# A change to a kernel

A Trainium2 kernel in Tile for eight cores. Each change is traced through the code before it is run; then its result is given, and at the end why.

## The inputs

From the reference program:

~~~python
kernel_name = 'mk_perceiver_d1_seqx_r4_b5f8c8'
~~~

The reference program's inputs, by name, type and shape, before any split over the cores:

~~~text
x: bfloat16 [64, 32, 256]
ctx_768: bfloat16 [64, 257, 192]
L0_xattn_Wq: bfloat16 [256, 256]
L0_xattn_bq: bfloat16 [256]
L0_xattn_Wk: bfloat16 [192, 256]
L0_xattn_bk: bfloat16 [256]
L0_xattn_Wv: bfloat16 [192, 256]
L0_xattn_bv: bfloat16 [256]
L0_xattn_Wo: bfloat16 [256, 256]
L0_xattn_bo: bfloat16 [256]
L0_attn_W: bfloat16 [256, 256]
L0_attn_proj: bfloat16 [256]
L0_attn_concat_w: bfloat16 [256, 512]
L0_attn_concat_b: bfloat16 [256]
L0_ffn_Wg: bfloat16 [8, 256]
L0_ffn_W1: bfloat16 [8, 1024, 256]
L0_ffn_b1: bfloat16 [8, 1024]
L0_ffn_Wo: bfloat16 [256, 512]
L0_ffn_bo: bfloat16 [256]
~~~

## The kernel

This version passes the check below.

~~~python
import ml_dtypes
import numpy as np
import concourse.bass as bass
import concourse.tile as tile
from concourse import mybir
F32 = mybir.dt.float32
BF = mybir.dt.bfloat16
U32 = mybir.dt.uint32
I32 = mybir.dt.int32
AF = mybir.ActivationFunctionType
OP = mybir.AluOpType
EN = mybir.EngineType
GROUPS = [list(range(8))]
NEG = -1e30
def input_shard_spec():
    ax = ("core_a", "core_b", "hbm")
    return {
        "x": (ax, None, None),
        "ctx_768": (ax, None, None),
        "L0_ffn_W1": (ax, None, None),
        "L0_ffn_b1": (ax, None),
        "L0_ffn_Wo": (ax, None),
        "L0_attn_concat_w": (ax, None),
    }
def _table():
    b = np.zeros((128, 408), np.float32)
    p = np.arange(128)
    def tt(i):
        return 8 * ((i // 8) % 8) + 2 * ((i % 8) // 2) + i // 64
    b[:, 0:128] = np.eye(128)
    b[:, 128:136] = np.where(p[:, None] // 16 == np.arange(8)[None, :], 0.25, 0.0)
    pn = ((p % 32) // 2) * 8 + (p // 32) * 2 + p % 2
    b[p, 136 + pn] = 1.0
    t, al = tt(p), p % 2
    b[:, 264:392] = np.where((t[None, :] < t[:, None]) & (al[None, :] == al[:, None]), 0.0, NEG)
    b[:, 392:396] = np.where((p[:, None] // 16) % 4 == np.arange(4)[None, :], 0.25, 0.0)
    b[:, 396:404] = np.arange(8)[None, :]
    b[:, 404] = -0.5
    b[:, 405] = 1.0
    return b.astype(ml_dtypes.bfloat16)
def kernel(tc, ins, outs):
    nc = tc.nc
    x, ctxd = ins["x"], ins["ctx_768"]
    out = outs[0]
    V, S, T, P, SY = nc.vector, nc.scalar, nc.tensor, nc.gpsimd, nc.sync
    btd = nc.inline_tensor(_table(), name="btab")
    with tc.sbuf_pool(name="sb", bufs=1) as sb, tc.sbuf_pool(name="wk", bufs=3) as wk, tc.psum_pool(name="ps", bufs=1) as pp:
        cnt = {"tp": 0, "mm": 0}
        def tp(i=None):
            if i is None:
                i = cnt["tp"] % 2
                cnt["tp"] += 1
            return pp.tile([128, 1024], BF, tag=f"tp{i}", name="tp")
        def mm(i=None):
            if i is None:
                i = cnt["mm"] % 2
                cnt["mm"] += 1
            return pp.tile([128, 512], F32, tag=f"mm{i}", name="mm")
        def big():
            return pp.tile([128, 2, 512], F32, tag="S", name="S", bufs=2)
        warm = sb.tile([1, 8], F32, name="warm")
        V.memset(warm[:], 0.0)
        S.activation(warm[:], warm[:], AF.Exp)
        xn = sb.tile([128, 2, 256], BF, name="xn")
        for h in range(2):
            SY.dma_start(out=xn[:, h], in_=x[:, :, :].rearrange("(b s) q c -> s b q c", s=2)[h])
        idb = sb.tile([128, 408], BF, name="idb")
        SY.dma_start(out=idb[:], in_=btd[:, :])
        ident = idb[:, 0:128]
        ind8 = idb[:, 128:136]
        perm = idb[:, 136:264]
        cmask = idb[:, 264:392]
        onec = idb[:, 405:406]
        rows = sb.tile([4, 128], BF, name="rows")
        rows2 = sb.tile([4, 128], BF, name="rows2")
        for i, (rt, nm) in enumerate([(rows, "L0_xattn_bq"), (rows, "L0_xattn_bk")]):
            P.dma_start(out=rt[2 * (i % 2):2 * (i % 2) + 2, :], in_=ins[nm][:].rearrange("(a b) -> a b", b=128))
        ctx = sb.tile([128, 8, 384], BF, name="ctx")
        def load_ctx(h):
            SY.dma_start(out=ctx[:, 4 * h:4 * h + 4],
                         in_=ctxd[:, 0:256, :].rearrange("(b s) (p k) c -> s p b (k c)", k=2, s=2)[h])
        wq = sb.tile([128, 2, 256], BF, name="wq")
        S.dma_start(out=wq[:], in_=ins["L0_xattn_Wq"][:, :].rearrange("(k p) n -> p k n", p=128))
        load_ctx(0)
        wkv1 = sb.tile([128, 2, 2, 256], BF, name="wkv1")
        wkv2 = sb.tile([128, 2, 256], BF, name="wkv2")
        def load_kv(i, nm):
            w = ins[nm][:, :]
            S.dma_start(out=wkv1[:, i], in_=bass.AP(w.tensor, w.offset, [[256, 128], [64 * 256, 2], [1, 256]]))
        load_kv(0, "L0_xattn_Wk")
        ctail = sb.tile([8, 192], BF, name="ctail")
        P.dma_start(out=ctail[:], in_=ctxd[:, 256, :])
        w1n = sb.tile([128, 2, 4, 256], BF, name="w1n")
        SY.dma_start(out=w1n[:], in_=ins["L0_ffn_W1"][0, :, :].rearrange("(a p h) d -> p a h d", a=2, h=4))
        load_kv(1, "L0_xattn_Wv")
        b1n = sb.tile([128, 2, 4], BF, name="b1n")
        P.dma_start(out=b1n[:], in_=ins["L0_ffn_b1"][0, :].rearrange("(a p h) -> p a h", a=2, h=4))
        wos = sb.tile([32, 512], BF, name="wos")
        S.dma_start(out=wos[:], in_=ins["L0_ffn_Wo"][:, :])
        cws = sb.tile([32, 512], BF, name="cws")
        S.dma_start(out=cws[:], in_=ins["L0_attn_concat_w"][:, :])
        load_ctx(1)
        for i, (rt, nm) in enumerate([(rows2, "L0_xattn_bv"), (rows2, "L0_attn_proj")]):
            P.dma_start(out=rt[2 * (i % 2):2 * (i % 2) + 2, :], in_=ins[nm][:].rearrange("(a b) -> a b", b=128))
        wg = sb.tile([8, 256], BF, name="wg")
        P.dma_start(out=wg[:], in_=ins["L0_ffn_Wg"][:, :])
        wox = sb.tile([128, 2, 256], BF, name="wox")
        SY.dma_start(out=wox[:], in_=ins["L0_xattn_Wo"][:, :].rearrange("(k p) n -> p k n", p=128))
        brow = sb.tile([128, 3, 256], BF, name="brow")
        wat = sb.tile([128, 2, 256], BF, name="wat")
        def load_brow(i, nm):
            SY.dma_start(out=brow[:, i], in_=ins[nm][:].rearrange("(o n) -> o n", o=1).to_broadcast([128, 256]))
        load_brow(0, "L0_xattn_bo")
        SY.dma_start(out=wat[:], in_=ins["L0_attn_W"][:, :].rearrange("(k p) n -> p k n", p=128))
        load_brow(1, "L0_ffn_bo")
        load_brow(2, "L0_attn_concat_b")
        ft = sb.tile([128, 13], F32, name="ft")
        iota8 = ft[:, 4:12]
        mhalf = ft[:, 12:13]
        def layernorm(src, dst, n):
            st = wk.tile([128, 2, 6], F32, name="st")
            mv = wk.tile([128, 2, 2], F32, name="mv")
            rs = wk.tile([128, 2, 1], F32, name="rs")
            for i in range(n):
                V.bn_stats(st[:, i], src[:, i])
                V.bn_aggr(mv[:, i], st[:, i])
            V.tensor_scalar(mv[:, 0:n, 1:2], mv[:, 0:n, 1:2], 1e-5, None, OP.add)
            P.tensor_tensor(rs[:, 0:n], mv[:, 0:n, 1:2], mhalf.unsqueeze(1).to_broadcast([128, n, 1]), OP.pow)
            for i in range(n):
                V.tensor_scalar(dst[:, i], src[:, i], mv[:, i, 0:1], rs[:, i, 0:1], OP.subtract, OP.mult)
        cols = sb.tile([128, 8], F32, name="cols")
        xl = sb.tile([128, 2, 256], BF, name="xl")
        xlT = sb.tile([128, 2, 256], BF, name="xlT")
        qT = sb.tile([128, 2, 256], BF, name="qT")
        qbd = sb.tile([128, 2, 4, 256], BF, name="qbd")
        def queries():
            V.tensor_copy(ft[:], idb[:, 392:405])
            layernorm(xn, xl, 2)
            t = tp()
            T.transpose(t[:, 0:4], rows[:, :], ident[0:4, 0:4])
            V.tensor_copy(cols[:, 0:4], t[:, 0:4])
            t1 = tp()
            for s in range(2):
                for k in range(2):
                    T.transpose(t1[:, k * 256 + s * 128:k * 256 + s * 128 + 128], xl[:, s, k * 128:k * 128 + 128], ident)
            V.tensor_copy(xlT[:].rearrange("p a b -> p (a b)"), t1[:, 0:512])
            for f in range(2):
                m = mm()
                for k in range(2):
                    T.matmul(m[:, 0:256], wq[:, k, f * 128:f * 128 + 128], xlT[:, k, :], start=(k == 0), stop=(k == 1))
                S.activation(qT[:, f], m[:, 0:256], AF.Identity, bias=cols[:, f:f + 1])
        def spread(i):
            V.tensor_copy(wkv2[0:64, i], wkv1[64:128, i, 1])
            V.tensor_copy(wkv2[64:128, i], wkv1[0:64, i, 0])
        def query_blocks():
            for h in range(4):
                V.tensor_scalar(qbd[:, :, h, :], qT[:], ft[:, h:h + 1], None, OP.mult)
        cT1 = sb.tile([128, 2, 8, 128], BF, name="cT1")
        cT2 = sb.tile([128, 8, 128], BF, name="cT2")
        kT = sb.tile([128, 2, 2, 8, 128], BF, name="kT")
        vv = sb.tile([128, 8, 2, 16, 17], BF, name="vv")
        P.memset(vv[:, :, :, :, 16:17], 1.0)
        pT = sb.tile([128, 8, 2, 2, 2, 4, 32], BF, name="pT")
        rall = sb.tile([128, 2, 256], BF, name="rall")
        ys = [sb.tile([128, 256], BF, name=f"ys{s}") for s in range(2)]
        den = sb.tile([128, 2, 16], F32, name="den")
        def keys(s):
            b0 = 4 * s
            t = tp()
            for k in range(2):
                for b in range(4):
                    T.transpose(t[:, k * 512 + b * 128:k * 512 + b * 128 + 128], ctx[:, b0 + b, k * 256:k * 256 + 128], ident)
            V.tensor_copy(cT1[:, :, b0:b0 + 4, :], t[:].rearrange("p (k b n) -> p k b n", k=2, b=4))
            t = tp()
            for b in range(4):
                T.transpose(t[:, b * 128:b * 128 + 128], ctx[:, b0 + b, 128:256], ident)
            V.tensor_copy(cT2[:, b0:b0 + 4, :], t[:, 0:512].rearrange("p (b n) -> p b n", b=4))
        def key_proj(s):
            b0 = 4 * s
            for f in range(2):
                ms = big()
                for k in range(2):
                    T.matmul(ms[:, k], wkv1[:, 0, k, f * 128:f * 128 + 128], cT1[:, k, b0:b0 + 4, :], start=True, stop=False)
                for k in range(2):
                    T.matmul(ms[:, k], wkv2[64 * k:64 * k + 64, 0, f * 128:f * 128 + 128], cT2[64 * k:64 * k + 64, b0:b0 + 4, :], start=False, stop=True)
                S.activation(kT[:, f, :, b0:b0 + 4, :], ms[:].rearrange("p k (b n) -> p k b n", b=4), AF.Identity, bias=cols[:, 2 + f:3 + f])
        def scores(b):
            sc = big()
            for k in range(2):
                for f in range(2):
                    for g in range(2):
                        T.matmul(sc[:, g, (2 * k + f) * 128:(2 * k + f) * 128 + 128],
                                 kT[64 * g:64 * g + 64, f, k, b, :],
                                 qbd[64 * g:64 * g + 64, f, :, b * 32:b * 32 + 32], start=True, stop=True)
            S.activation(pT[:, b].rearrange("p a b c d e -> p a (b c d e)"), sc[:], AF.Exp)
        def values(b):
            ms = [mm(), mm()]
            for k in range(2):
                for j in range(2):
                    T.matmul(ms[k][:, j * 256:j * 256 + 256], cT1[:, k, b + j, :], wkv1[:, 1, k, :], start=True, stop=False)
                    T.matmul(ms[k][:, j * 256:j * 256 + 256], cT2[64 * k:64 * k + 64, b + j, :], wkv2[64 * k:64 * k + 64, 1, :], start=False, stop=True)
            for k in range(2):
                V.tensor_copy(vv[:, b:b + 2, k, :, 0:16], ms[k][:].rearrange("p (b h d) -> p b h d", b=2, h=16))
        part = [[sb.tile([128, 16, 16], dt, name=f"{nm}{s}") for nm, dt in (("otl", F32), ("oo", BF))] for s in range(2)]
        def attend(s):
            b0 = 4 * s
            otl, oo = part[s]
            mt = mm()
            T.matmul(mt[:, 0:256], ct1[:, b0:b0 + 4, :], wkv1[:, 1, 0, :], start=True, stop=False)
            T.matmul(mt[:, 0:256], ct2[:, b0:b0 + 4, :], wkv2[0:64, 1, :], start=False, stop=True)
            V.tensor_tensor(otl[:], mt[:, 0:256].rearrange("p (h d) -> p h d", h=16), ptl[:, s].unsqueeze(2).to_broadcast([128, 16, 16]), OP.mult)
            mo = mm()
            for h in range(16):
                f, g, hh = h // 8, (h // 4) % 2, h % 4
                for k in range(2):
                    for b in range(4):
                        T.matmul(mo[32 * b:32 * b + 32, h * 17:h * 17 + 17], pT[:, b0 + b, g, k, f, hh, :], vv[:, b0 + b, k, h, :],
                                 start=(k == 0), stop=(k == 1), tile_position=(0, 32 * b))
            mo3 = mo[:, 0:272].rearrange("p (h d) -> p h d", h=16)
            V.tensor_tensor(den[:, s], mo3[:, :, 16], ptl[:, s], OP.add)
            rden = wk.tile([128, 16], F32, name="rden")
            V.reciprocal(rden[:], den[:, s])
            V.tensor_tensor(otl[:], otl[:], mo3[:, :, 0:16], OP.add)
            V.tensor_tensor(oo[:], otl[:], rden[:].unsqueeze(2).to_broadcast([128, 16, 16]), OP.mult)
        def project(s):
            otl, oo = part[s]
            t = tp()
            for f in range(2):
                T.transpose(t[:, f * 128:f * 128 + 128], oo[:, 8 * f:8 * f + 8, :], ident)
            oT = wk.tile([128, 2, 16, 4, 2], BF, name="oT")
            for f in range(2):
                V.tensor_scalar(oT[:, f], t[:, f * 128:f * 128 + 128].rearrange("p (b s a) -> p s b a", b=4, a=2), cols[:, 4 + f:5 + f], None, OP.add)
            my = mm()
            for f in range(2):
                T.matmul(my[:, 0:256], oT[:, f], wox[:, f, :], start=(f == 0), stop=False)
            T.matmul(my[:, 0:256], perm, xn[:, s], start=False, stop=True)
            V.tensor_tensor(ys[s][:], my[:, 0:256], brow[:, 0, :], OP.add)
        pack = sb.tile([128, 2304], BF, name="pack")
        w1m = sb.tile([128, 2, 4, 256], BF, name="w1m")
        wall = sb.tile([128, 8, 2304], BF, name="wall")
        def w1_shift():
            for a in range(2):
                for h in range(4):
                    V.tensor_scalar(w1m[:, a, h], w1n[:, a, h], w1n[:, a, h, 255:256], None, OP.subtract)
            V.tensor_copy(w1m[:, :, :, 255], b1n[:])
        def w1_flip(k):
            t = tp()
            for a in range(2):
                for h in range(4):
                    T.transpose(t[:, a * 512 + h * 128:a * 512 + h * 128 + 128], w1m[:, a, h, k * 128:k * 128 + 128], ident)
            V.tensor_copy(pack[:, k * 1024:k * 1024 + 1024], t[:])
        def small_flip():
            t = tp()
            for c in range(4):
                T.transpose(t[:, c * 32:c * 32 + 32], cws[:, c * 128:c * 128 + 128], ident[0:32, 0:32])
            for h in range(4):
                T.transpose(t[:, 128 + h * 32:160 + h * 32], wos[:].rearrange("d (p h) -> d h p", h=4)[:, h, :], ident[0:32, 0:32])
            V.tensor_copy(pack[:, 2048:2304], t[:, 0:256])
        def send_weights():
            with tc.collective(replica_groups=GROUPS, shared_outs=[wall[:]], sems=1, stream="w") as cc:
                cc.remote_dma_broadcast_einops(wall[:], pack[:], remote_sem=cc.sems[0], repeat="R p f -> S p R f")
                cc.wait_inc(cc.sems[0], 16, acquire=[wall[:]])
        ct1 = sb.tile([128, 8, 32], BF, name="ct1")
        ct2 = sb.tile([64, 8, 32], BF, name="ct2")
        ktl = sb.tile([128, 2, 8], BF, name="ktl")
        prod = sb.tile([128, 2, 8, 32], BF, name="prod")
        ptl = sb.tile([128, 2, 16], F32, name="ptl")
        def tail_keys():
            t2 = tp()
            T.transpose(t2[:, 0:8], ctail[:, 0:128], ident[0:8, 0:8])
            T.transpose(t2[0:64, 8:16], ctail[:, 128:192], ident[0:8, 0:8])
            for dst, src in ((ct1[:], t2[:, 0:8]), (ct2[:], t2[0:64, 8:16])):
                n = dst.shape[0]
                V.tensor_copy(dst.rearrange("p (s b) q -> p s b q", s=2),
                              src.rearrange("p (b s) -> p s b", s=2).unsqueeze(3).to_broadcast([n, 2, 4, 32]))
            m = mm()
            for f in range(2):
                T.matmul(m[:, f * 8:f * 8 + 8], wkv1[:, 0, 0, f * 128:f * 128 + 128], ct1[:, :, 0], start=True, stop=False)
                T.matmul(m[:, f * 8:f * 8 + 8], wkv2[0:64, 0, f * 128:f * 128 + 128], ct2[:, :, 0], start=False, stop=True)
            for f in range(2):
                V.tensor_scalar(ktl[:, f], m[:, f * 8:f * 8 + 8], cols[:, 2 + f:3 + f], None, OP.add)
            for f in range(2):
                V.tensor_tensor(prod[:, f], qT[:, f].rearrange("p (b q) -> p b q", q=32),
                                ktl[:, f].unsqueeze(2).to_broadcast([128, 8, 32]), OP.mult)
        def tail_scores():
            m = mm()
            for s in range(2):
                for f in range(2):
                    T.matmul(m[:, s * 16 + f * 8:s * 16 + f * 8 + 8], prod[:, f, 4 * s:4 * s + 4, :], ind8, start=True, stop=True)
            S.activation(ptl[:].rearrange("p s h -> p (s h)"), m[:, 0:32], AF.Exp)
        prep = sb.tile([128, 2, 128], BF, name="prep")
        wgm = sb.tile([8, 256], BF, name="wgm")
        wgT = sb.tile([128, 2, 8], BF, name="wgT")
        def small_prep():
            V.tensor_scalar(wgm[:], wg[:], wg[:, 255:256], None, OP.subtract)
            V.memset(wgm[:, 255:256], 0.0)
            t = tp()
            T.transpose(t[:, 16:20], rows2[:, :], ident[0:4, 0:4])
            for k in range(2):
                T.transpose(t[:, k * 8:k * 8 + 8], wgm[:, k * 128:k * 128 + 128], ident[0:8, 0:8])
            V.tensor_copy(cols[:, 4:8], t[:, 16:20])
            V.tensor_copy(wgT[:].rearrange("p a b -> p (a b)"), t[:, 0:16])
            V.tensor_copy(prep[:], cols[:, 6:8].unsqueeze(2).to_broadcast([128, 2, 128]))
        with tc.manual_schedule(engines={EN.PE, EN.DVE, EN.Activation, EN.Pool}):
            queries()
            keys(0)
            spread(0)
            query_blocks()
            key_proj(0)
            tail_keys()
            scores(0)
            w1_shift()
            tail_scores()
            w1_flip(0)
            scores(1)
            w1_flip(1)
            small_flip()
            send_weights()
            spread(1)
            scores(2)
            values(0)
            scores(3)
            keys(1)
            key_proj(1)
            values(2)
            small_prep()
            scores(4)
            attend(0)
            scores(5)
            values(4)
            scores(6)
            project(0)
            scores(7)
            values(6)
            attend(1)
            project(1)
        okf = wk.tile([128, 32], F32, name="okf")
        oks = wk.tile([128, 32], F32, name="oks")
        okc = wk.tile([128, 1], F32, name="okc")
        okb = wk.tile([128, 1], BF, name="okb")
        den2 = den[:].rearrange("p s h -> p (s h)")
        V.tensor_scalar(okf[:], den2, 1e-20, None, OP.is_ge)
        V.scalar_tensor_tensor(oks[:], den2, 1e30, okf[:], OP.is_le, OP.mult, accum_out=okc[:])
        V.tensor_copy(okb[:], okc[:])
        m = mm()
        T.matmul(m[0:1, 0:1], okb[:], onec, start=True, stop=True)
        oki = sb.tile([1, 1], I32, name="oki")
        V.tensor_copy(oki[:], m[0:1, 0:1])
        good = nc.values_load(oki[0:1, 0:1], min_val=0, max_val=4096)
        with tc.If(good < 4096):
            for b in range(8):
                s, bl = b // 4, b % 4
                for f in range(2):
                    for g in range(2):
                        r = slice(64 * g, 64 * g + 64)
                        qc = wk.tile([128, 4, 32], BF, name="qc")
                        V.tensor_copy(qc[r], qbd[r, f, :, b * 32:b * 32 + 32])
                        sc = big()
                        for k in range(2):
                            T.matmul(sc[:, 0, k * 128:k * 128 + 128], qc[r].rearrange("p a b -> p (a b)"), kT[r, f, k, b, :], start=True, stop=True)
                        T.matmul(sc[:, 0, 256:257], qc[r].rearrange("p a b -> p (a b)"), ktl[r, f, b:b + 1], start=True, stop=True)
                        sl = wk.tile([128, 257], F32, name="sl")
                        V.tensor_scalar(sl[:], sc[:, 0, 0:257], 10000.0, -10000.0, OP.min, OP.max)
                        nm = wk.tile([128, 1], F32, name="nmx")
                        V.tensor_reduce(nm[:], sl[:], mybir.AxisListType.X, OP.max, negate=True)
                        pe = wk.tile([128, 257], BF, name="pe")
                        S.activation(pe[:], sl[:], AF.Exp, bias=nm[:])
                        t = tp()
                        for k in range(2):
                            T.transpose(t[:, k * 128:k * 128 + 128], pe[:, k * 128:k * 128 + 128], ident)
                            V.tensor_copy(pT[:, b, g, k, f].rearrange("p a b -> p (a b)"), t[:, k * 128:k * 128 + 128])
                        for hh in range(4):
                            h = f * 8 + g * 4 + hh
                            V.tensor_copy(ptl[32 * bl:32 * bl + 32, s, h:h + 1], pe[32 * hh:32 * hh + 32, 256:257])
            for s in range(2):
                attend(s)
                project(s)
        for s in range(2):
            with tc.collective(replica_groups=GROUPS, shared_outs=[rall[64 * s:64 * s + 64]], sems=1) as cc:
                cc.remote_dma_broadcast_einops(rall[64 * s:64 * s + 64], ys[s][:], remote_sem=cc.sems[0],
                                               rearrange="R (S t q) c -> S (R q) t c", sizes={"t": 2})
                cc.wait_inc(cc.sems[0], 16, acquire=[rall[64 * s:64 * s + 64]])
        xf, xfT, x3, x3b, comb, gls = [], [], [], [], [], []
        def over_time(s):
            xa = sb.tile([128, 1, 256], BF, name=f"xa{s}")
            layernorm(rall[:, s:s + 1], xa, 1)
            t = tp(s)
            for k in range(2):
                T.transpose(t[:, k * 128:k * 128 + 128], xa[:, 0, k * 128:k * 128 + 128], ident)
            xaT = sb.tile([128, 2, 128], BF, name=f"xaT{s}")
            V.tensor_copy(xaT[:].rearrange("p a b -> p (a b)"), t[:, 0:256])
            m = mm(s)
            for f in range(2):
                for k in range(2):
                    T.matmul(m[:, f * 128:f * 128 + 128], wat[:, k, f * 128:f * 128 + 128], xaT[:, k, :], start=(k == 0), stop=(k == 1))
            hp = sb.tile([128, 2, 128], BF, name=f"hp{s}")
            S.activation(hp[:].rearrange("p a b -> p (a b)"), m[:, 0:256], AF.Tanh)
            m = mm(s)
            for k in range(2):
                T.matmul(m[:, 0:128], prep[:, k, :], hp[:, k, :], start=(k == 0), stop=(k == 1))
            lg = sb.tile([128, 128], F32, name=f"lg{s}")
            V.tensor_tensor(lg[:], m[:, 0:128], cmask, OP.add)
            mx = sb.tile([128, 1], F32, name=f"mx{s}")
            V.tensor_reduce(mx[:], lg[:], mybir.AxisListType.X, OP.max, negate=True)
            at = sb.tile([128, 128], BF, name=f"at{s}")
            rsum = sb.tile([128, 1], F32, name=f"rsum{s}")
            S.activation(at[:], lg[:], AF.Exp, bias=mx[:], accum_out=rsum[:])
            V.reciprocal(rsum[:], rsum[:])
            an = sb.tile([128, 128], BF, name=f"an{s}")
            V.tensor_scalar(an[:], at[:], rsum[:], None, OP.mult)
            t = tp(s)
            T.transpose(t[:, 0:128], an[:], ident)
            aT = sb.tile([128, 128], BF, name=f"aT{s}")
            V.tensor_copy(aT[:], t[:, 0:128])
            m = mm(s)
            for k in range(2):
                T.matmul(m[:, k * 128:k * 128 + 128], xa[:, 0, k * 128:k * 128 + 128], aT[:], start=True, stop=True)
            cxT = sb.tile([128, 2, 128], BF, name=f"cxT{s}")
            V.tensor_copy(cxT[:].rearrange("p a b -> p (a b)"), m[:, 0:256])
            m = mm(s)
            for c in range(4):
                src = xaT if c < 2 else cxT
                T.matmul(m[:, 0:256], src[:, c % 2, :], wall[:, :, 2048 + c * 32:2080 + c * 32],
                         start=(c == 0), stop=(c == 3))
            x3_ = sb.tile([128, 1, 256], F32, name=f"x3{s}")
            V.tensor_tensor(x3_[:, 0], m[:, 0:256], brow[:, 2, :], OP.add)
            ot = sb.tile([128, 256], F32, name=f"ot{s}")
            S.activation(ot[:], x3_[:, 0], AF.Tanh)
            for h in range(2):
                V.tensor_copy(ot[64 * h:64 * h + 2], xa[64 * h:64 * h + 2, 0])
            V.tensor_tensor(x3_[:, 0], ot[:], rall[:, s], OP.add)
            xf_ = sb.tile([128, 1, 256], BF, name=f"xf{s}")
            layernorm(x3_, xf_, 1)
            x3b_ = sb.tile([128, 256], F32, name=f"x3b{s}")
            P.tensor_tensor(x3b_[:], x3_[:, 0], brow[:, 1, :], OP.add)
            V.memset(xf_[:, :, 255:256], 1.0)
            t = tp(s)
            for k in range(2):
                T.transpose(t[:, k * 128:k * 128 + 128], xf_[:, 0, k * 128:k * 128 + 128], ident)
            xfT_ = sb.tile([128, 2, 128], BF, name=f"xfT{s}")
            V.tensor_copy(xfT_[:].rearrange("p a b -> p (a b)"), t[:, 0:256])
            m = mm(s)
            for k in range(2):
                T.matmul(m[:, 0:8], xfT_[:, k, :], wgT[:, k, :], start=(k == 0), stop=(k == 1))
            gl = sb.tile([128, 8], F32, name=f"gl{s}")
            V.tensor_copy(gl[:], m[:, 0:8])
            m8 = wk.tile([128, 8], F32, name="m8")
            i8 = wk.tile([128, 8], U32, name="i8")
            V.max(m8[:], gl[:])
            V.max_index(i8[:], m8[:], gl[:])
            i2 = wk.tile([128, 2], F32, name="i2")
            V.tensor_copy(i2[:], i8[:, 0:2])
            nm = wk.tile([128, 1], F32, name="nm")
            V.tensor_scalar(nm[:], m8[:, 0:1], -1.0, None, OP.mult)
            ge = wk.tile([128, 8], F32, name="ge")
            zz = wk.tile([128, 1], F32, name="zz")
            S.activation(ge[:], gl[:], AF.Exp, bias=nm[:], accum_out=zz[:])
            sel = wk.tile([128, 8], F32, name="sel")
            V.tensor_scalar(sel[:], iota8, i2[:, 0:1], None, OP.is_equal)
            V.scalar_tensor_tensor(sel[:], iota8, i2[:, 1:2], sel[:], OP.is_equal, OP.add)
            s12 = wk.tile([128, 1], F32, name="s12")
            V.tensor_tensor(sel[:], sel[:], ge[:], OP.mult)
            V.tensor_reduce(s12[:], sel[:], mybir.AxisListType.X, OP.add)
            V.scalar_tensor_tensor(s12[:], zz[:], 1e-9, s12[:], OP.mult, OP.add)
            V.reciprocal(s12[:], s12[:])
            cb = sb.tile([128, 8], F32, name=f"comb{s}")
            V.tensor_scalar(cb[:], sel[:], s12[:], None, OP.mult)
            return xfT_, x3b_, cb
        chain = [over_time(0), over_time(1)]
        for s in range(2):
            xfT_, x3b_, cb = chain[s]
            acc = None
            for e in range(8):
                ab = big()
                for h in (1, 0):
                    for k in range(2):
                        T.matmul(ab[:, h], xfT_[:, k, :], wall[:, e, k * 1024 + h * 512:k * 1024 + h * 512 + 512],
                                 start=(k == 0), stop=(k == 1))
                sg = wk.tile([128, 512], BF, name="sg")
                S.activation(sg[:], ab[:, 1], AF.Sigmoid)
                gg = wk.tile([128, 512], BF, name="gg")
                V.scalar_tensor_tensor(gg[:], ab[:, 0], cb[:, e:e + 1], sg[:], OP.mult, OP.mult)
                if acc is None:
                    acc = gg
                else:
                    nacc = wk.tile([128, 512], BF, name="acc")
                    V.tensor_tensor(nacc[:], acc[:], gg[:], OP.add)
                    acc = nacc
            t = tp(s)
            for h in range(4):
                T.transpose(t[:, h * 128:h * 128 + 128], acc[:, h * 128:h * 128 + 128], ident)
            gT = wk.tile([128, 4, 128], BF, name="gT")
            V.tensor_copy(gT[:].rearrange("p a b -> p (a b)"), t[:, 0:512])
            m = mm(s)
            for h in range(4):
                T.matmul(m[:, 0:256], gT[:, h], wall[:, :, 2176 + h * 32:2208 + h * 32], start=(h == 0), stop=(h == 3))
            yo = wk.tile([128, 256], BF, name="yo")
            V.tensor_tensor(yo[:], m[:, 0:256], x3b_[:], OP.add)
            gat = sb.tile([128, 8, 256], BF, name=f"gat{s}")
            with tc.collective(replica_groups=GROUPS, shared_outs=[gat[:]], sems=1) as cc:
                cc.remote_dma_broadcast_einops(gat[:], yo[:], remote_sem=cc.sems[0], repeat="R p f -> S p R f")
                cc.wait_inc(cc.sems[0], 16, acquire=[gat[:]])
            for hs in range(2):
                for al in range(2):
                    eng = SY if al == 0 else S
                    dst = out[:, :, :].rearrange("(t u) (j v a) c -> u v a t j c", u=2, v=2, a=2)[hs, s, al]
                    eng.dma_start(out=dst, in_=gat[64 * hs + al:64 * hs + 64:2])
~~~

## The check

Each version is built for the chip and then run in the instruction-level simulator with its race detector on. The run must end, and the outputs must be finite and agree with the reference within bounds. A version can fail by a data race, a semaphore race, a deadlock, NaN or inf, wrong values, a read of memory that it has not written, or a refusal by the build. The simulator fills memory that was never written with NaN and refuses most reads of bytes that still belong to an earlier tile. Tile gives a tile its slot at its first write; tiles of one tag take their slots in the order in which the code first writes them, while other ready work may be reordered; a deadlock over slots is found when the kernel is built. The race detector takes semaphore waits and drains, with what follows from them, as order. Queue order serves between TensorE's matmuls and transposes, except in the row-tile case below; on another engine it does not order a compute instruction's write after an earlier compute instruction's read, whatever the distance. It also counts as data races, when nothing orders them, two engines on one PSUM bank and 32-partition quadrant, reads included; two matmuls from different row tiles of one tiling mode into one bank and quadrant; and two Pool instructions in which different Q7 cores both read or both write the same 16 partitions, the cores being counted from each operand's start partition. A wait on an engine's compute instruction covers its earlier compute instructions. Most reads of SBUF or PSUM bytes last written under another tensor's name are refused, padding included.

## Change 1, to the kernel above

~~~diff
--- before.py
+++ after.py
@@ -55,9 +55,20 @@
             if i is None:
                 i = cnt["mm"] % 2
                 cnt["mm"] += 1
-            return pp.tile([128, 512], F32, tag=f"mm{i}", name="mm")
+            return pp.tile([128, 384], F32, tag=f"mm{i}", name="mm")
         def big():
             return pp.tile([128, 2, 512], F32, tag="S", name="S", bufs=2)
+        zf = sb.tile([128, 512], BF, name="zf")
+        V.memset(zf[:], 0.0)
+        def keep_busy(n, cols=128):
+            if cols > 128:
+                t = big()
+                for _ in range(n):
+                    T.matmul(t[:, 0, 0:cols], zf[:, 0:128], zf[:, 0:cols], start=True, stop=True)
+                return
+            t = pp.tile([128, 128], F32, tag=f"fill{cnt['mm'] % 2}", name="fill")
+            for _ in range(n):
+                T.matmul(t[:, 0:cols], zf[:, 0:128], zf[:, 0:cols], start=True, stop=True)
         warm = sb.tile([1, 8], F32, name="warm")
         V.memset(warm[:], 0.0)
         S.activation(warm[:], warm[:], AF.Exp)
@@ -100,10 +111,11 @@
         cws = sb.tile([32, 512], BF, name="cws")
         S.dma_start(out=cws[:], in_=ins["L0_attn_concat_w"][:, :])
         load_ctx(1)
-        for i, (rt, nm) in enumerate([(rows2, "L0_xattn_bv"), (rows2, "L0_attn_proj")]):
-            P.dma_start(out=rt[2 * (i % 2):2 * (i % 2) + 2, :], in_=ins[nm][:].rearrange("(a b) -> a b", b=128))
         wg = sb.tile([8, 256], BF, name="wg")
-        P.dma_start(out=wg[:], in_=ins["L0_ffn_Wg"][:, :])
+        def late_loads():
+            for i, (rt, nm) in enumerate([(rows2, "L0_xattn_bv"), (rows2, "L0_attn_proj")]):
+                P.dma_start(out=rt[2 * (i % 2):2 * (i % 2) + 2, :], in_=ins[nm][:].rearrange("(a b) -> a b", b=128))
+            P.dma_start(out=wg[:], in_=ins["L0_ffn_Wg"][:, :])
         wox = sb.tile([128, 2, 256], BF, name="wox")
         SY.dma_start(out=wox[:], in_=ins["L0_xattn_Wo"][:, :].rearrange("(k p) n -> p k n", p=128))
         brow = sb.tile([128, 3, 256], BF, name="brow")
@@ -116,7 +128,8 @@
         load_brow(2, "L0_attn_concat_b")
         ft = sb.tile([128, 13], F32, name="ft")
         iota8 = ft[:, 4:12]
-        mhalf = ft[:, 12:13]
+        mhalf = sb.tile([128, 1], F32, name="mhalf")
+        V.memset(mhalf[:], -0.5)
         def layernorm(src, dst, n):
             st = wk.tile([128, 2, 6], F32, name="st")
             mv = wk.tile([128, 2, 2], F32, name="mv")
@@ -125,7 +138,7 @@
                 V.bn_stats(st[:, i], src[:, i])
                 V.bn_aggr(mv[:, i], st[:, i])
             V.tensor_scalar(mv[:, 0:n, 1:2], mv[:, 0:n, 1:2], 1e-5, None, OP.add)
-            P.tensor_tensor(rs[:, 0:n], mv[:, 0:n, 1:2], mhalf.unsqueeze(1).to_broadcast([128, n, 1]), OP.pow)
+            P.tensor_tensor(rs[:, 0:n], mv[:, 0:n, 1:2], mhalf[:].unsqueeze(1).to_broadcast([128, n, 1]), OP.pow)
             for i in range(n):
                 V.tensor_scalar(dst[:, i], src[:, i], mv[:, i, 0:1], rs[:, i, 0:1], OP.subtract, OP.mult)
         cols = sb.tile([128, 8], F32, name="cols")
@@ -133,17 +146,18 @@
         xlT = sb.tile([128, 2, 256], BF, name="xlT")
         qT = sb.tile([128, 2, 256], BF, name="qT")
         qbd = sb.tile([128, 2, 4, 256], BF, name="qbd")
-        def queries():
+        def query_norm():
+            layernorm(xn, xl, 2)
             V.tensor_copy(ft[:], idb[:, 392:405])
-            layernorm(xn, xl, 2)
-            t = tp()
-            T.transpose(t[:, 0:4], rows[:, :], ident[0:4, 0:4])
-            V.tensor_copy(cols[:, 0:4], t[:, 0:4])
-            t1 = tp()
+        def query_flip():
+            t = tp()
             for s in range(2):
                 for k in range(2):
-                    T.transpose(t1[:, k * 256 + s * 128:k * 256 + s * 128 + 128], xl[:, s, k * 128:k * 128 + 128], ident)
-            V.tensor_copy(xlT[:].rearrange("p a b -> p (a b)"), t1[:, 0:512])
+                    T.transpose(t[:, k * 256 + s * 128:k * 256 + s * 128 + 128], xl[:, s, k * 128:k * 128 + 128], ident)
+            T.transpose(t[:, 512:516], rows[:, :], ident[0:4, 0:4])
+            V.tensor_copy(xlT[:].rearrange("p a b -> p (a b)"), t[:, 0:512])
+            V.tensor_copy(cols[:, 0:4], t[:, 512:516])
+        def query_proj():
             for f in range(2):
                 m = mm()
                 for k in range(2):
@@ -159,7 +173,6 @@
         cT2 = sb.tile([128, 8, 128], BF, name="cT2")
         kT = sb.tile([128, 2, 2, 8, 128], BF, name="kT")
         vv = sb.tile([128, 8, 2, 16, 17], BF, name="vv")
-        P.memset(vv[:, :, :, :, 16:17], 1.0)
         pT = sb.tile([128, 8, 2, 2, 2, 4, 32], BF, name="pT")
         rall = sb.tile([128, 2, 256], BF, name="rall")
         ys = [sb.tile([128, 256], BF, name=f"ys{s}") for s in range(2)]
@@ -174,7 +187,7 @@
             t = tp()
             for b in range(4):
                 T.transpose(t[:, b * 128:b * 128 + 128], ctx[:, b0 + b, 128:256], ident)
-            V.tensor_copy(cT2[:, b0:b0 + 4, :], t[:, 0:512].rearrange("p (b n) -> p b n", b=4))
+            S.activation(cT2[:, b0:b0 + 4, :], t[:, 0:512].rearrange("p (b n) -> p b n", b=4), AF.Copy)
         def key_proj(s):
             b0 = 4 * s
             for f in range(2):
@@ -194,13 +207,14 @@
                                  qbd[64 * g:64 * g + 64, f, :, b * 32:b * 32 + 32], start=True, stop=True)
             S.activation(pT[:, b].rearrange("p a b c d e -> p a (b c d e)"), sc[:], AF.Exp)
         def values(b):
-            ms = [mm(), mm()]
-            for k in range(2):
-                for j in range(2):
-                    T.matmul(ms[k][:, j * 256:j * 256 + 256], cT1[:, k, b + j, :], wkv1[:, 1, k, :], start=True, stop=False)
-                    T.matmul(ms[k][:, j * 256:j * 256 + 256], cT2[64 * k:64 * k + 64, b + j, :], wkv2[64 * k:64 * k + 64, 1, :], start=False, stop=True)
-            for k in range(2):
-                V.tensor_copy(vv[:, b:b + 2, k, :, 0:16], ms[k][:].rearrange("p (b h d) -> p b h d", b=2, h=16))
+            ms = big()
+            for j in range(2):
+                for k in range(2):
+                    T.matmul(ms[:, k, j * 256:j * 256 + 256], cT1[:, k, b + j, :], wkv1[:, 1, k, :], start=True, stop=False)
+                for k in range(2):
+                    T.matmul(ms[:, k, j * 256:j * 256 + 256], cT2[64 * k:64 * k + 64, b + j, :], wkv2[64 * k:64 * k + 64, 1, :], start=False, stop=True)
+            for k in range(2):
+                V.tensor_copy(vv[:, b:b + 2, k, :, 0:16], ms[:, k].rearrange("p (b h d) -> p b h d", b=2, h=16))
         part = [[sb.tile([128, 16, 16], dt, name=f"{nm}{s}") for nm, dt in (("otl", F32), ("oo", BF))] for s in range(2)]
         def attend(s):
             b0 = 4 * s
@@ -248,7 +262,10 @@
             for a in range(2):
                 for h in range(4):
                     T.transpose(t[:, a * 512 + h * 128:a * 512 + h * 128 + 128], w1m[:, a, h, k * 128:k * 128 + 128], ident)
-            V.tensor_copy(pack[:, k * 1024:k * 1024 + 1024], t[:])
+            if k:
+                S.activation(pack[:, k * 1024:k * 1024 + 1024], t[:], AF.Copy)
+            else:
+                V.tensor_copy(pack[:, k * 1024:k * 1024 + 1024], t[:])
         def small_flip():
             t = tp()
             for c in range(4):
@@ -302,16 +319,20 @@
             V.tensor_copy(wgT[:].rearrange("p a b -> p (a b)"), t[:, 0:16])
             V.tensor_copy(prep[:], cols[:, 6:8].unsqueeze(2).to_broadcast([128, 2, 128]))
         with tc.manual_schedule(engines={EN.PE, EN.DVE, EN.Activation, EN.Pool}):
-            queries()
+            keep_busy(12, 512)
+            query_norm()
+            late_loads()
+            P.memset(vv[:, :, :, :, 16:17], 1.0)
+            query_flip()
             keys(0)
+            query_proj()
             spread(0)
             query_blocks()
             key_proj(0)
+            w1_shift()
+            scores(0)
+            w1_flip(0)
             tail_keys()
-            scores(0)
-            w1_shift()
-            tail_scores()
-            w1_flip(0)
             scores(1)
             w1_flip(1)
             small_flip()
@@ -319,17 +340,18 @@
             spread(1)
             scores(2)
             values(0)
+            tail_scores()
             scores(3)
             keys(1)
+            values(2)
             key_proj(1)
-            values(2)
             small_prep()
             scores(4)
             attend(0)
             scores(5)
             values(4)
+            project(0)
             scores(6)
-            project(0)
             scores(7)
             values(6)
             attend(1)
~~~

### Trace

**Step 1. The hunks in order.**
- `mm()` shrinks from 512 to 384 fp32 columns (1536 bytes), tags mm0/mm1.
- New `zf` (bf16, 1024 bytes) and `keep_busy`, which uses tag S above 128 columns and tags fill0/fill1 otherwise.
- The rows2 and wg DMAs move into `late_loads`.
- `mhalf` becomes its own tile, and its use in `layernorm` follows.
- `queries` splits into `query_norm`, `query_flip` and `query_proj`, with one tp tile in place of two.
- The `vv` memset moves into the manual block.
- The cT2 copy, and the pack copy for k=1, go to ScalarE.
- `values` takes one `big()` instead of two `mm()`.
- The schedule is reordered: `tail_keys`, `tail_scores`, `values(2)`, `project(0)`, `w1_shift`.

**Step 2. Does any user of `mm()` still index past column 384?** `query_proj` uses 0:256. `tail_keys` ends at 16 and `tail_scores` at 32. `attend` uses 0:256 for mt, and mo ends at 15*17+17 = 272. `project` uses 0:256. `over_time` reaches 256 at most, the check uses column 0, and the final FFN uses 0:256. The one 512-column user was `values`, which now has `big()`. No index overruns.

**Step 3. PSUM space.** A PSUM tile is padded to a bank: tp0, tp1, mm0 and mm1 take one bank each, and S takes two slots of two banks, 8 in all. Would fill0 or fill1 be a ninth? The only call is `keep_busy(12, 512)`; 512 > 128 returns inside the first branch, so the `pp.tile` line of the fill tile is never reached. The total stays at 8. Thanks to the padding, the 1536-byte mm tile does not push mm1 across a bank edge.

**Step 4. `keep_busy`.** Each of 12 matmuls has lhsT `zf[:, 0:128]` and rhs `zf[:, 0:512]`, both written by `V.memset(zf[:], 0.0)`. The output `t[:, 0, 0:512]` is 2048 bytes, exactly one bank. All 12 use start=True over the full array, so rewrites of the bank are TensorE in queue order. Nobody reads t. The next S tiles are the two of `key_proj(0)`: the first takes the other slot, and the second waits only for matmuls 1 to 12, which lie earlier in the PE order.

**Step 5. `mhalf`.** `V.memset(mhalf[:], -0.5)` writes all 128 rows under the new name before the first pow. `mhalf[:].unsqueeze(1)` is [128,1,1], broadcast to [128,n,1], matching `rs[:, 0:n]` for n=2 and n=1. Operands are in SBUF, legal on Pool. `ft` is now copied after `layernorm`; its readers are `query_blocks` (ft[:, h]) and iota8 much later, both after that copy.

**Step 6. Moved loads.** `late_loads` writes rows2[0:2], rows2[2:4] and wg. The first readers are `wgm` and the rows2 transpose in `small_prep`, which is called far later in code order. Tile sees the write before the read and places the semaphore. No earlier call touches either tile: `project` needs cols[4:6] and comes after `small_prep`.

**Step 7. The `vv` memset.** It fills column 16 of each 17, while `values` writes 0:16. The bytes are disjoint, and the memset is first in code order, so an overlap seen by the tracker would only add a wait on an earlier instruction. `attend` reads `vv[:, b0+b, k, h, :]` with all 17 written. Pool's neighbours here, the pow and the memset, both start at partition 0, so each Q7 core keeps its own partitions.

**Step 8. `query_flip`.** Four transposes fill t[:, 0:512]: k=0,s=0 at 0:128 and k=1,s=1 at 384:512. The rows transpose fills 512:516, byte 1024, an even count from an aligned word; the Trainium skill's PSUM page says a 2-byte transpose places such elements at their own addresses. It also clears the bank's bits, but nothing accumulates there. Could a 4-row operand beside 128-row ones count as two row tiles? It starts at partition 0 in another tiling mode, so it is no second row tile of one mode. Both copies read only written columns, and `cols[:, 0:4]` precedes the bias read in `query_proj`.

**Step 9. `values` with `big()`.** Bank k holds ms[:, k]. First trip, j=0: full-row starts into banks 0 and 1 at columns 0:256, then the 64-row stops, k=0 from partitions 0–63 to bank 0 and k=1 from 64–127 to bank 1. The two row tiles therefore meet in different banks. Last trip, j=1: start=True clears the bits of the whole bank, but the j=0 group in that bank has already had its second matmul, and the clear leaves data alone. 256:512 then accumulates properly. The copy reads `ms[:, k]`, 2·16·16 = 512 columns, all written. The values equal the old ones.

**Step 10. ScalarE copies.** `cT2` receives [128,4,128] from bf16 PSUM. The skill's PSUM page lets ScalarE read any dtype at element alignment, and the output is in SBUF, so no narrow PSUM write arises. `pack[:, 1024:2048]` takes t's full 1024 columns. `send_weights` then depends on writers on two engines, DVE for 0:1024 and 2048:2304 and ScalarE for the middle; all three come earlier in code and are tracked by tile.

**Step 11. Reordered calls.** `tail_keys` reads ct tiles, `wkv2[0:64, 0]` (from `spread(0)`), qT and cols[2:4], all earlier. `tail_scores` reads prod after `tail_keys`, and writes ptl before `attend(0)`. `values(0)` follows `spread(1)`. `values(2)` needs batches 2 and 3 from `keys(0)`. `attend(0)` has scores 0–3 and values 0 and 2 before it; `project(0)` has `small_prep` and `attend(0)`. `attend(1)` has scores 4–7 and values 4 and 6.

**Step 12. Slots under the fixed order.** tp runs 0 (flip), 1, 0 (keys), 1 (`w1_flip(0)`), 0 (`tail_keys`), each release resting on readers earlier in code. S runs filler, two for key_proj, scores 0, 1, 2, values(0), scores 3, and so on, one live allocation after another. mt and mo in `attend` always differ in parity. Every wait points backward in all engine orders, so no cycle forms.

**Step 13. Weighing.** No fault was found. The riskiest new access is the accumulation in `values`' shared two-bank tile, closed by `ms[:, k, j * 256:j * 256 + 256]` with both matmuls of j=0 issued before j=1 starts. Residual doubt lies in how the builder places 1536-byte PSUM tiles, which bank padding answers. The forecast is that the version passes.

Verdict before the run: it passes the check (chance of passing: 86 in 100).

### Result

The version passed the check.

## Why change 1 passed

A near version read memory that it had not written, or went out of bounds:

~~~text
concourse.bass_interp.WorkerFailure: Worker process crashed during simulation: 1 (exit code 1), 2 (exit code 1), 3 (exit code 1), 4 (exit code 1), 5 (exit code 1), 6 (exit code 1), 7 (exit code 1), 8 (exit code 1)
Worker 1 raised RuntimeError: Attempt to read data for sbuf tensor cols_148 (id: 27) accessed memory that's uninitialized
(The other workers' errors are in this exception's `raised`, and on stderr.)
~~~

From that version to this one:

~~~diff
--- before.py
+++ after.py
@@ -346,4 +346,5 @@
             values(2)
             key_proj(1)
+            small_prep()
             scores(4)
             attend(0)
@@ -352,5 +353,4 @@
             project(0)
             scores(6)
-            small_prep()
             scores(7)
             values(6)
~~~

The place that the near version breaks is the order of `small_prep()` and `project(0)`. `small_prep` is the only writer of the upper half of `cols`, by `V.tensor_copy(cols[:, 4:8], t[:, 16:20])`; `query_flip` writes only `cols[:, 0:4]`. `project` reads `cols[:, 4 + f:5 + f]`.

Change 1 moves `project(0)` ahead of `scores(6)`. In the printed schedule `small_prep()` still stands before `scores(4)`, so columns 4 and 5 are written before `project(0)` reads them, and Tile orders the read after that write.

The near version calls `small_prep()` after `scores(6)`, hence after `project(0)`. Its first `project(0)` then reads bytes nobody has written, and the message names that tensor: "sbuf tensor cols_148 ... uninitialized". The rule is the check's refusal to read unwritten memory; Tile tracks accesses in code order and cannot order a read after a write that the code issues later. The message names the tensor and not the instruction, but the only line that differs is the `small_prep()` call, and `project(0)` is the only reader of columns 4 and 5 before it.

The shared tile in `values` also holds: the two 64-row matmuls go to different banks, and the j=0 group is finished before the j=1 start clears the bits.

The trace in hindsight. Steps 6 and 11 decided it: "`project` needs cols[4:6] and comes after `small_prep`", and "`project(0)` has `small_prep` and `attend(0)`". The near version breaks exactly that order.

Step 13 ranked the accumulation in `values` as riskiest; the near run shows the `cols` order to be a real fault point, already closed in steps 6 and 11.

In step 12, "mt and mo in `attend` always differ in parity" holds, but its tp list "0 (flip), 1, 0 (keys), 1 (`w1_flip(0)`), 0 (`tail_keys`)" is correct as far as it goes and was only not carried through the later calls.

The result settles the doubt over 1536-byte PSUM tiles for the build and simulator; the chip was not run.

To carry over. When calls in a fixed schedule are reordered, list for each moved reader which call writes each column of a shared tile, and check that this call still comes earlier in the code.
